# A change to a kernel

A Trainium2 kernel in raw Bass. Each change is traced through the code before it is run; then its result is given, and at the end why.

## The inputs

From the reference program:

~~~python
kernel_name = 'mk_decoder_preln_d2_seqx_r8_c7dfa6'
~~~

The reference program's inputs, by name, type and shape:

~~~text
x: float32 [32, 64, 128]
ctx_1024: float32 [32, 64, 128]
L0_attn_w_qkv: float32 [384, 128]
L0_attn_b_qkv: float32 [384]
L0_attn_ln_gamma: float32 [128]
L0_attn_ln_beta: float32 [128]
L0_xattn_w_q: float32 [128, 128]
L0_xattn_b_q: float32 [128]
L0_xattn_w_k: float32 [32, 128]
L0_xattn_b_k: float32 [32]
L0_xattn_w_v: float32 [32, 128]
L0_xattn_b_v: float32 [32]
L0_xattn_w_o: float32 [128, 128]
L0_xattn_b_o: float32 [128]
L0_ffn_gate_w: float32 [8, 128]
L0_ffn_lb_bias: float32 [8]
L0_ffn_expert_gate_w: float32 [8, 64, 128]
L0_ffn_expert_up_w: float32 [8, 64, 128]
L0_ffn_expert_down_w: float32 [8, 128, 64]
L0_ffn_shared_gate_w: float32 [128, 128]
L0_ffn_shared_up_w: float32 [128, 128]
L0_ffn_shared_down_w: float32 [128, 128]
L1_attn_Wkqv: float32 [16, 128, 264]
L1_attn_bkqv: float32 [16, 264]
L1_attn_Wp: float32 [128, 128]
L1_attn_bp: float32 [128]
L1_xattn_Wq: float32 [128, 128]
L1_xattn_bq: float32 [128]
L1_xattn_Wk: float32 [128, 128]
L1_xattn_bk: float32 [128]
L1_xattn_Wv: float32 [128, 128]
L1_xattn_bv: float32 [128]
L1_xattn_Wo: float32 [128, 128]
L1_xattn_bo: float32 [128]
L1_xattn_w1: float32 [64, 3]
L1_xattn_b1: float32 [64]
L1_xattn_w2: float32 [64, 64]
L1_xattn_b2: float32 [64]
L1_xattn_w3: float32 [1, 64]
L1_xattn_b3: float32 [1]
L1_ffn_w1: float32 [512, 128]
L1_ffn_conv_w: float32 [512, 1, 3]
L1_ffn_conv_b: float32 [512]
L1_ffn_w2: float32 [128, 512]
~~~

## The kernel

This version passes the check below. Parts that the changes do not touch are left out, as marked.

~~~python
from collections import namedtuple
from contextlib import ExitStack
import numpy as np
import concourse.bass as bass
from concourse import mybir
F32 = mybir.dt.float32
BF16 = mybir.dt.bfloat16
I32 = mybir.dt.int32
ALU = mybir.AluOpType
ACT = mybir.ActivationFunctionType
AX = mybir.AxisListType
B, S, D = 32, 64, 128
H, DH = 16, 8
P = 128
TILES = B * S // P
PAIRS = TILES // 2
TOK = 2 * P
PB = TOK // S
G = 4
HG = H // G
UNIT = 2 * HG * S
VW = DH + 1
E8, FI = 8, 64
FC = 5
# ... lines 25 to 27 left out
MLP = 64
ROUND = 1.5 * 2.0 ** 23
PACKS = {
    "A": [("ident", P), ("headmask", HG), ("A_wq", D), ("A_wk", D), ("A_wv", D),
          ("A_bq", 1), ("A_bk", 1), ("A_bv", D), ("gamma", 1), ("beta", 1)],
# ... lines 33 to 39 stand in the diff
          ("E_headblk", H), ("E_featsel", 18)],
    "F": [("F_w1", HID), ("F_cw", 3 * HID), ("F_cb", HID), ("F_w2", HC * D)],
# ... lines 42 to 45 left out
    def __init__(self, sem, base=0):
        self.sem, self.base = sem, base
    def at(self, n):
        return self.base + (max(n, 0) if isinstance(n, int) else n)
def offsets():
    at, width = {}, {}
# ... lines 52 to 58 left out
STAGES = "ABCDEF"
def build(nc, x_in, ctx_in, packs_in, out):
    at, width = offsets()
    with ExitStack() as ctx:
        def sb(name, shape, dt=F32):
            return ctx.enter_context(nc.sbuf_tensor(name, shape, dt))
        def sems(stage, names):
            return named({n: Signal(ctx.enter_context(nc.semaphore(f"{stage}_{n}"))) for n in names.split()})
# ... lines 67 to 77 left out
        def bc(ap, axis, n):
            a = ap.unsqueeze(axis)
            shape = list(a.shape)
            shape[axis] = n
            return a.broadcast_to(shape)
        wt = {p: sb(f"w_{p}", [P, n]) for p, n in width.items() if p in STAGES}
        def w(name, rows=P):
            pack, o, n = at[name]
            return wt[pack][0:rows, o:o + n]
        x = sb("x", [P, TILES, D])
        ones = sb("ones", [P, P])
        xm = sb("xm", [P, 2, D])
        xn = sb("xn", [P, 2, D])
# ... lines 91 to 94 left out
        rstd = sb("rstd", [P, 2, 1])
        minus_half = sb("minus_half", [P, 2, 1])
# ... lines 97 to 102 stand in the diff
        shifted = sb("shifted", [P, G, UNIT])
        probs = sb("probs", [P, G, UNIT])
        probsT = sb("probsT", [P, 2, 4, P])
        rsum = sb("rsum", [P, 2, H])
        heads = sb("heads", [P, 2, D])
        headsT = sb("headsT", [P, TOK])
# ... lines 109 to 117 stand in the diff
        ksb = sb("ksb", [P, PB, H])
        squares = sb("squares", [P, G, UNIT])
        fpair = sb("fpair", [P, 3, 2, H])
# ... lines 121 to 132 left out
        score = sb("score", [P, TILES, E8])
# ... lines 134 to 158 left out
        outstep = sb("outstep", [P, 2])
        psS = [ctx.enter_context(nc.psum_tensor(f"psS{i}", [P, 512], F32)) for i in range(2)]
# ... lines 161 to 168 stand in the diff
        loads = {"A": load.A, "B": load.B, "C": load.C, "D": load.D, "E": load.E, "F": load.F}
        init = sems("init", "pool")
        ident = w("ident")
        def pair(t, j):
            return t[:, bass.ds(2 * j, 2), :]
        def tile_of(t, j):
            if isinstance(j, int):
                return lambda a: t[:, 2 * j + a, :]
            return lambda a: t[:, bass.ds(2 * j + a, 1), :].rearrange("p o d -> p (o d)")
        def norm_stats(dve, n, j, src, freed, count):
# ... lines 179 to 191 left out
        def norm_apply(dve, n, j, src, dst, freed, count):
            dve.wait_ge(n.rstd.sem, n.rstd.at(j + 1))
            dve.wait_ge(freed.sem, freed.at(count))
            for a in range(2):
                nc.vector.tensor_scalar(dst[:, a, :], src(a), mv[:, a, 0:1], rstd[:, a, :],
                                        ALU.subtract, ALU.mult).then_inc(n.normed.sem, 1)
        def norm_signals(prefix=""):
            return signals("stats:2 aggr:2 vareps:1 rstd:1 normed:2 xT_ps:1", prefix)
        def attention(st, wst=None, affine=False, cross=False, wide=False, out_proj=True, scale=DH ** -0.5,
                      queries=True, values=True, guard=False):
# ... lines 202 to 243 stand in the diff
            act.wait_ge(a.projected[0].sem, a.projected[0].at(a.projected[1] * j))
            if a.affine:
                nc.scalar.activation(xT[:], psK[:, 0:TOK], ACT.Identity, bias=w("beta"), scale=w("gamma")).then_inc(s.xT.sem, 1)
            else:
# ... lines 248 to 262 stand in the diff
            dve.wait_ge(s.pv.sem, s.pv.at(G * j))
            v = psV[:, 0:PB * 64].rearrange("p (b q d) -> p b q d", b=PB, d=DH)
            bias = w(a.w + "_bv").rearrange("p (e q d) -> p e q d", e=2, d=DH)
            for e in range(2):
# ... lines 267 to 296 stand in the diff
            if a is E1:
                act.wait_ge(e.z.sem, e.z.at(G * j + g - 3))
# ... lines 299 to 301 left out
            nc.scalar.activation(probs[:, g, :], shifted[:, g, :], ACT.Exp, scale=a.scale).then_inc(s.exp.sem, 1)
        def pe_transpose(pe, a, j, g):
# ... lines 304 to 315 stand in the diff
            if g == 0:
                pe.wait_ge(s.v.sem, s.v.at(2 * j + 2))
                pe.wait_ge(s.heads.sem, s.heads.at(j))
            pe.wait_ge(s.pT.sem, s.pT.at(G * j + g + 1))
            for t in range(2):
                for q in range(2):
                    hp = 2 * g + q
                    for b in range(2):
                        last = nc.tensor.matmul(O[64 * b:64 * b + 64, t, 2 * hp:2 * hp + 2, :],
# ... lines 325 to 334 stand in the diff
            for t in range(2):
                ins = nc.vector.tensor_tensor(heads[:, t, :].rearrange("p (h d) -> p h d", h=H), O[:, t, :, 0:DH],
                                              bc(rsum[:, t, :], 2, DH), ALU.mult)
            if not a.guard:
                ins.then_inc(s.heads.sem, 1)
                return
            ins.then_inc(s.nans.sem, 1)
            dve.wait_ge(s.nans.sem, s.nans.at(2 * j + 1))
            nc.vector.tensor_tensor(isnan[:], heads[:], heads[:], ALU.not_equal).then_inc(s.nans.sem, 1)
# ... lines 344 to 358 stand in the diff
        def act_headsT(act, a, j):
# ... lines 360 to 424 stand in the diff
            nc.vector.scalar_tensor_tensor(out=ksb[:], in0=bc(ksum[:], 2, H), scalar=bk64[:], in1=bc(w("E_headblk"), 1, PB),
                                           op0=ALU.add, op1=ALU.mult).then_inc(e.ksb.sem, 1)
        def pe_means(pe, a, j):
# ... lines 428 to 431 left out
            for b in range(PB):
                o = 64 * (b % 2)
                last = nc.tensor.matmul(psO[o:o + 64, (b // 2) * H:(b // 2 + 1) * H], qT[:, b * S:(b + 1) * S], ksb[:, b, :],
# ... lines 435 to 454 left out
        def dve_keep(dve, a, j):
            dve.wait_ge(e.z2.sem, e.z2.at(G * j + G))
            dve.wait_ge(e.z.sem, e.z.at(G * j + G))
            nc.vector.tensor_scalar(feat[:, 2:4, bass.ds(2 * j, 2), :], fpair[:, 1:3, :, :], 1.0, None, ALU.mult).then_inc(e.kept2.sem, 1)
            nc.vector.tensor_scalar(feat[:, 1, bass.ds(2 * j, 2), :].rearrange("p t (g h) -> p t g h", h=HG),
                                    rowmax[:].rearrange("p g t h -> p t g h"), 1.0, None, ALU.mult).then_inc(e.kept.sem, 1)
        def dve_kept_softmax(dve, a, j, g):
            s = a.s
            dve.wait_ge(s.exp.sem, s.exp.at(G * j + g - 3))
            nc.vector.tensor_tensor(shifted[:, g, :].rearrange("p (t h m) -> p t h m", t=2, m=S),
                                    kept[:, bass.ds(2 * j, 2), g * 256:(g + 1) * 256].rearrange("p t (h m) -> p t h m", m=S),
                                    bc(over_t[:, bass.ds(2 * j, 2), HG * g:HG * g + HG], 3, S), ALU.mult).then_inc(s.shift.sem, 1)
        def temperature_dve(dve):
            z, p2, r = feat[:, 2, :, :], feat[:, 3, :, :], fwork[:]
            dve.wait_ge(e.kept.sem, e.kept.at(PAIRS))
# ... lines 470 to 708 left out
        def pe_second(pe, j, t):
# ... lines 710 to 716 left out
            for k in range(HC):
                last = nc.tensor.matmul(psV[:, t * D:(t + 1) * D], hT[:, t, k * P:(k + 1) * P], w2q[:, k * D:(k + 1) * D],
# ... lines 719 to 725 left out
        def dve_second_residual(dve, j, t):
            n = 2 * j + t + 1
            dve.wait_ge(f.out_ps.sem, f.out_ps.at(n))
            dve.wait_ge(f.outstep.sem, f.outstep.at(n))
# ... lines 730 to 745 stand in the diff
                norm_rstd(pool, a.n, j, a.n0.normed, 2 * j + 2)
            else:
                norm_rstd(pool, a.n, j, a.n.normed, 2 * j)
        def sync_context(sp, a):
            def step(j):
                sp.wait_ge(a.projected[0].sem, a.projected[0].at(j))
                sp.dma_start(cT[:], ctx_in[:, bass.ds(j * TOK, TOK)]).then_inc(a.s.ctx.sem, 16)
# ... lines 753 to 756 left out
        def sync_statistics(sp, a):
# ... lines 758 to 767 left out
            sp.dma_start(cT[:], ctx_in[:, 0:TOK]).then_inc(a.s.ctx.sem, 16)
            over_pairs(sp, step, PAIRS - 1)
            step(PAIRS - 1, more=False)
        def over_pairs(eng, step, last):
# ... lines 772 to 900 stand in the diff
        def experts_pe(pe):
            over_pairs(pe, lambda j: pe_hidden(pe, j), PAIRS)
# ... lines 903 to 914 left out
            def step(j, norm=True):
                if norm:
                    dve_stage_norm(dve, cn, j + 1)
                dve_hidden(dve, j)
# ... lines 919 to 941 left out
            def step(i):
                pe_tokens(pe, i + 1)
                for t in range(2):
                    pe_conv(pe, i + 1, t)
                    pe_second(pe, i, t)
# ... lines 947 to 953 left out
            def step(i):
                act_shifts(act, i + 1)
                for t in range(2):
                    act_hiddenT(act, i, t)
                    act_silu(act, i + 1, t)
# ... lines 959 to 967 left out
            def front(i):
                dve_stage_norm(dve, fn, i)
                dve_quantise(dve, i)
            def unit(i):
                for t in range(2):
                    dve_bias(dve, i, t)
                for t in range(2):
                    dve_quantise_hidden(dve, i, t)
# ... lines 976 to 990 left out
        A = attention("A", affine=True, out_proj=False)
        Bx = attention("B", cross=True)
        c, cn = sems("C", "xT logits_ps logits gate_up silu hidden sig route sel tally total_ps wd selmat sel_ps selp shared "
                          "selT mask_ps masked down_ps res"), norm_signals()
        Dw = attention("D", wide=True, scale=D ** -0.5)
        E1 = attention("E1", wst="E", cross=True, values=False, out_proj=False)
# ... lines 997 to 1002 stand in the diff
        block = ctx.enter_context(nc.Block())
        @block.sync
# ... lines 1005 to 1096 left out
def layouts(i):
# ... lines 1098 to 1105 left out
        return np.repeat(v, P, axis=0)
# ... lines 1107 to 1130 left out
    c.update({
# ... lines 1132 to 1136 left out
        "C_first": over(np.arange(E8, 0, -1).astype(f)),
        "C_sel": rows((np.arange(E8)[:, None, None] == 2 * lw[None, :, None] + (r // 64)[None, None, :]).astype(f).reshape(E8, 4 * P)),
# ... lines 1139 to 1145 stand in the diff
        "D_causal": np.where(np.arange(S)[None, :] <= (r % S)[:, None], 0.0, -1e30).astype(f),
    })
# ... lines 1148 to 1181 left out
~~~

## The check

Each version is built for the chip and then run in the instruction-level simulator with its race detector on. The run must end, and the outputs must be finite and agree with the reference within bounds. A version can fail by a data race, a semaphore race, a deadlock, NaN or inf, wrong values, a read of memory that it has not written, or a refusal by the build. The simulator fills memory that was never written with NaN and refuses most reads of bytes that still belong to an earlier tile. The race detector takes semaphore waits and drains, with what follows from them, as order. Queue order serves between TensorE's matmuls and transposes, except in the row-tile case below; on another engine it does not order a compute instruction's write after an earlier compute instruction's read, whatever the distance. It also counts as data races, when nothing orders them, two engines on one PSUM bank and 32-partition quadrant, reads included; two matmuls from different row tiles of one tiling mode into one bank and quadrant; and two Pool instructions in which different Q7 cores both read or both write the same 16 partitions, the cores being counted from each operand's start partition. A wait on an engine's compute instruction covers its earlier compute instructions. Most reads of SBUF or PSUM bytes last written under another tensor's name are refused, padding included.

## Change 1, to the kernel above

~~~diff
--- before.py
+++ after.py
@@ -33,7 +33,7 @@
     "B": [("B_wq", D), ("B_wk", D), ("B_wv", D), ("B_bq", 1), ("B_bk", 1), ("B_bv", D), ("B_wo", D), ("B_bo", D)],
     "C": [("C_gate", E8), ("C_lb", E8), ("C_wg", FC * P), ("C_wu", FC * P), ("C_wd", FC * D),
           ("C_first", E8), ("C_sel", 4 * P)],
-    "D": [("D_wq", H * D), ("D_wk", H * D), ("D_wv", D), ("D_bq", H), ("D_bk", H), ("D_bv", D),
+    "D": [("D_wqT", H * D), ("D_wkT", H * D), ("D_wv", D), ("D_bq", H), ("D_bk", H), ("D_bv", D),
           ("D_wo", D), ("D_bo", D), ("D_causal", S)],
     "E": [("E_wq", D), ("E_wk", D), ("E_wv", D), ("E_bq", 1), ("E_bk", 1), ("E_bv", D), ("E_wo", D), ("E_bo", D),
           ("E_w1", MLP), ("E_b1", 1), ("E_w2", MLP), ("E_b2", 1), ("E_w3", 64), ("E_b3", 1),
@@ -97,6 +97,7 @@
         xT = sb("xT", [P, TOK])
         cT = sb("cT", [P, TOK])
         qT = sb("qT", [P, TOK])
+        keybias = sb("keybias", [P, HG])
         kx = sb("kx", [P, HG, TOK])
         vbd = sb("vbd", [P, PB, H // 2, 2, VW])
         rowmax = sb("rowmax", [P, G, 2, HG])
@@ -109,9 +110,14 @@
         zeros = sb("zeros", [P, 2, D])
         isnan = sb("isnan", [P, 2, D], I32)
         qh = sb("qh", [P, 2, TOK])
-        kh = sb("kh", [P, 2, TOK])
+        biasprod = sb("biasprod", [P, H])
+        rowq = sb("rowq", [P, H])
+        colq = sb("colq", [P, H])
+        rowterm = sb("rowterm", [P, 2, H])
+        cmask = sb("cmask", [P, 2, UNIT])
         big = sb("big", [P, TILES * H * S])
         kept = big[:].rearrange("p (t c) -> p t c", t=TILES)
+        maps = big[:, FC * B * S:FC * B * S + H * D]
         hidden = big[:, 0:FC * B * S].rearrange("p (k n) -> p k n", k=FC)
         ksum = sb("ksum", [P, PB])
         bk64 = sb("bk64", [P, 1])
@@ -161,8 +167,10 @@
         psT = [ctx.enter_context(nc.psum_tensor(f"psT{i}", [P, 512], F32)) for i in range(2)]
         psO = ctx.enter_context(nc.psum_tensor("psO", [P, 512], F32))
         psV = ctx.enter_context(nc.psum_tensor("psV", [P, 512], F32))
+        scorebank = [psS[0], psS[1], None]
         psK = ctx.enter_context(nc.psum_tensor("psK", [P, 512], F32))
         psQ = ctx.enter_context(nc.psum_tensor("psQ", [P, 512], F32))
+        scorebank[2] = psQ
         psTb = [t[:, :].bitcast(BF16) for t in psT]
         O = psO[:, 0:2 * H * VW].rearrange("p (a h v) -> p a h v", a=2, h=H)
         load = sems("load", "x A B C D E F out")
@@ -202,42 +210,56 @@
             n = norm_signals() if queries else None
             n0 = norm_signals("first_") if affine else None
             s = signals(f"shift:{G} exp:{G} "
-                          + ("xT:1 rowmax:4 " + ("q_ps:16 k_ps:16 q:16 k:16 scores:16 " if wide else
-                                                 "q_ps:1 k_ps:1 q:1 k:1 scores:4 ")) * queries
+                          + ("xT:1 rowmax:4 " + ("q_ps:16 q:16 scores:16 row_ps:1 row:1 cmask:4 " if wide else
+                                                 "k_ps:1 q:1 k:4 scores:4 ")) * queries
                           + f"v_ps:1 v:2 tr:{G} pT:{G} pv:{G} recip:1 heads:1 res:1 " * values
                           + "headsT_ps:1 headsT:1 out_ps:1 " * out_proj + "ctx:16 " * cross
                           + f"masked:{G} " * wide + "nans:2 " * guard)
-            projected = (s.v_ps, 1) if values and not wide else (s.k_ps, H if wide else 1)
+            projected = (s.scores, H) if wide else (s.v_ps if values else s.k_ps, 1)
             return named(dict(st=st, w=wst or st, affine=affine, cross=cross, wide=wide, out_proj=out_proj, scale=scale,
-                              queries=queries, values=values, guard=guard, n=n, n0=n0, s=s, projected=projected))
+                              queries=queries, values=values, guard=guard, n=n, n0=n0, s=s, projected=projected,
+                              tbank=(lambda g: 0) if wide else (lambda g: g % 2)))
         def pe_front(pe, a, j):
             n, s = a.n, a.s
-            if a.queries:
-                pe.wait_ge(n.normed.sem, n.normed.at(2 * j + 2))
-                if a.wide:
-                    pe.wait_ge(s.q.sem, s.q.at(H * j))
-                else:
-                    pe.wait_ge(s.k.sem, s.k.at(j))
+            if not a.queries:
+                return
+            pe.wait_ge(n.normed.sem, n.normed.at(2 * j + 2))
+            if a.wide:
+                pe.wait_ge(s.q.sem, s.q.at(H * j))
+            else:
+                pe.wait_ge(s.k.sem, s.k.at(HG * j))
+            if a is E1:
+                pe.wait_ge(e.ksum.sem, e.ksum.at(j))
+            for t in range(2):
+                last = nc.tensor.transpose(psK[:, t * P:(t + 1) * P], xn[:, t, :], ident)
+            last.then_inc(n.xT_ps.sem, 1)
+            pe.wait_ge(s.xT.sem, s.xT.at(j + 1))
+            if a.wide:
+                pe.wait_ge(s.pT.sem, s.pT.at(G * (j - 1)))
+                pe.wait_ge(s.row.sem, s.row.at(j))
                 for t in range(2):
-                    last = nc.tensor.transpose(psK[:, t * P:(t + 1) * P], xn[:, t, :], ident)
-                last.then_inc(n.xT_ps.sem, 1)
-                pe.wait_ge(s.xT.sem, s.xT.at(j + 1))
+                    o = psT[0][:, t * H:(t + 1) * H]
+                    nc.tensor.matmul(o, xT[:, t * P:(t + 1) * P], rowq[:], start=True, stop=False)
+                    last = nc.tensor.matmul(o, ones[:], biasprod[:], start=False, stop=True)
+                last.then_inc(s.row_ps.sem, 1)
+                return
+            nc.tensor.matmul(psK[:, 0:TOK], w(a.w + "_wq"), xT[:], start=True, stop=True)
             if a.cross:
                 pe.wait_ge(s.ctx.sem, s.ctx.at(16 * j + 16))
+            nc.tensor.matmul(psK[:, TOK:2 * TOK], w(a.w + "_wk"), (cT if a.cross else xT)[:], start=True,
+                             stop=True).then_inc(s.k_ps.sem, 1)
+        def pe_value_projection(pe, a, j):
+            s = a.s
+            pe.wait_ge(s.v.sem, s.v.at(2 * j))
             if a.out_proj:
                 pe.wait_ge(s.res.sem, s.res.at(j - 1))
-            src = cT if a.cross else xT
-            if a.queries and not a.wide:
-                pe.wait_ge(s.q.sem, s.q.at(j))
-                nc.tensor.matmul(psQ[:, 0:TOK], w(a.w + "_wq"), xT[:], start=True, stop=True).then_inc(s.q_ps.sem, 1)
-                nc.tensor.matmul(psK[:, TOK:2 * TOK], w(a.w + "_wk"), src[:], start=True, stop=True).then_inc(s.k_ps.sem, 1)
-            if a.values:
-                pe.wait_ge(s.v.sem, s.v.at(2 * j))
-                for b in range(PB):
-                    for e in range(2):
-                        last = nc.tensor.matmul(psV[64 * e:64 * e + 64, b * 64:b * 64 + 64], src[:, b * S:(b + 1) * S],
-                                                w(a.w + "_wv")[:, 64 * e:64 * e + 64], start=True, stop=True)
-                last.then_inc(s.v_ps.sem, 1)
+            if a.cross:
+                pe.wait_ge(s.ctx.sem, s.ctx.at(16 * j + 16))
+            for b in range(PB):
+                for e in range(2):
+                    last = nc.tensor.matmul(psV[64 * e:64 * e + 64, b * 64:b * 64 + 64], (cT if a.cross else xT)[:, b * S:(b + 1) * S],
+                                            w(a.w + "_wv")[:, 64 * e:64 * e + 64], start=True, stop=True)
+            last.then_inc(s.v_ps.sem, 1)
         def act_tokens(act, a, j):
             n, s = a.n, a.s
             act.wait_ge(n.xT_ps.sem, n.xT_ps.at(j + 1))
@@ -248,15 +270,18 @@
                 nc.scalar.activation(xT[:], psK[:, 0:TOK], ACT.Copy).then_inc(s.xT.sem, 1)
         def act_queries(act, a, j):
             s = a.s
-            act.wait_ge(s.q_ps.sem, s.q_ps.at(j + 1))
+            act.wait_ge(s.k_ps.sem, s.k_ps.at(j + 1))
             act.wait_ge(s.scores.sem, s.scores.at(G * j))
-            nc.scalar.activation(qT[:], psQ[:, 0:TOK], ACT.Identity, bias=w(a.w + "_bq")).then_inc(s.q.sem, 1)
-        def dve_keys(dve, a, j):
-            s = a.s
-            dve.wait_ge(s.k_ps.sem, s.k_ps.at(j + 1))
-            dve.wait_ge(s.scores.sem, s.scores.at(G * j))
-            nc.vector.scalar_tensor_tensor(out=kx[:], in0=bc(psK[:, TOK:2 * TOK], 1, HG), scalar=w(a.w + "_bk"),
-                                           in1=bc(w("headmask"), 2, TOK), op0=ALU.add, op1=ALU.mult).then_inc(s.k.sem, 1)
+            nc.scalar.activation(qT[:], psK[:, 0:TOK], ACT.Identity, bias=w(a.w + "_bq")).then_inc(s.q.sem, 1)
+        def act_keys(act, a, j):
+            s = a.s
+            if isinstance(j, int) and j == 0:
+                act.wait_ge(kb[a.st].sem, kb[a.st].at(1))
+            act.wait_ge(s.k_ps.sem, s.k_ps.at(j + 1))
+            act.wait_ge(s.scores.sem, s.scores.at(G * j))
+            for h in range(HG):
+                nc.scalar.activation(kx[:, h, :], psK[:, TOK:2 * TOK], ACT.Identity, bias=keybias[:, h:h + 1],
+                                     scale=w("headmask")[:, h:h + 1]).then_inc(s.k.sem, 1)
         def dve_values(dve, a, j):
             s = a.s
             dve.wait_ge(s.v_ps.sem, s.v_ps.at(j + 1))
@@ -267,30 +292,35 @@
                 r = slice(64 * e, 64 * e + 64)
                 nc.vector.tensor_tensor(vbd[r, :, :, e, 0:DH], v[r, :, :, :], bc(bias[r, e, :, :], 1, PB),
                                         ALU.add).then_inc(s.v.sem, 1)
-        def pe_scores(pe, a, j, g):
-            s = a.s
-            if g == 0:
+        def pe_scores(pe, a, j, units):
+            s = a.s
+            if 0 in units:
                 pe.wait_ge(s.q.sem, s.q.at(j + 1))
-                pe.wait_ge(s.k.sem, s.k.at(j + 1))
-            pe.wait_ge(s.shift.sem, s.shift.at(G * j + g - 1))
-            r = slice(32 * g, 32 * g + 32)
+                pe.wait_ge(s.k.sem, s.k.at(HG * j + HG))
+            pe.wait_ge(s.shift.sem, s.shift.at(G * j + max(units[-1] - 2, 0)))
             for b in range(PB):
-                o = 64 * (b % 2)
-                last = nc.tensor.matmul(psS[g % 2][o:o + 64, (b // 2) * 256:(b // 2) * 256 + 256],
-                                        qT[r, b * S:(b + 1) * S], kx[r, :, b * S:(b + 1) * S], start=True, stop=True)
-            last.then_inc(s.scores.sem, 1)
-        def dve_softmax(dve, a, j, g):
-            s = a.s
+                for g in units:
+                    r, o = slice(32 * g, 32 * g + 32), 64 * (b % 2)
+                    last = nc.tensor.matmul(scorebank[g % 3][o:o + 64, (b // 2) * 256:(b // 2) * 256 + 256],
+                                            qT[r, b * S:(b + 1) * S], kx[r, :, b * S:(b + 1) * S], start=True, stop=True)
+                    if b == PB - 1:
+                        last.then_inc(s.scores.sem, 1)
+        def dve_rowmax(dve, a, j, g):
+            s = a.s
+            if a is E1 and g == 0:
+                dve.wait_ge(e.kept.sem, e.kept.at(j))
             dve.wait_ge(s.scores.sem, s.scores.at(G * j + g + 1))
-            sc = psS[g % 2][:, :].rearrange("p (r m) -> p r m", m=S)
-            mx = rowmax[:, g, :, :].rearrange("p t h -> p (t h)")
-            nc.vector.tensor_reduce(mx, sc, AX.X, ALU.max).then_inc(s.rowmax.sem, 1)
+            nc.vector.tensor_reduce(rowmax[:, g, :, :].rearrange("p t h -> p (t h)"),
+                                    scorebank[g % 3][:, :].rearrange("p (r m) -> p r m", m=S), AX.X, ALU.max).then_inc(s.rowmax.sem, 1)
+        def dve_shift(dve, a, j, g):
+            s = a.s
             dve.wait_ge(s.rowmax.sem, s.rowmax.at(G * j + g + 1))
             dve.wait_ge(s.exp.sem, s.exp.at(G * j + g - 3))
             if a is E1:
                 dve.wait_ge(e_stored[g].sem, e_stored[g].at(16 * j))
-            nc.vector.tensor_tensor(shifted[:, g, :].rearrange("p (r m) -> p r m", m=S), sc, bc(mx, 2, S),
-                                    ALU.subtract).then_inc(s.shift.sem, 1)
+            nc.vector.tensor_tensor(shifted[:, g, :].rearrange("p (r m) -> p r m", m=S),
+                                    scorebank[g % 3][:, :].rearrange("p (r m) -> p r m", m=S),
+                                    bc(rowmax[:, g, :, :].rearrange("p t h -> p (t h)"), 2, S), ALU.subtract).then_inc(s.shift.sem, 1)
         def act_exp(act, a, j, g):
             s = a.s
             act.wait_ge(s.shift.sem, s.shift.at(G * j + g + 1))
@@ -304,12 +334,12 @@
             s = a.s
             pe.wait_ge(s.exp.sem, s.exp.at(G * j + g + 1))
             for k in range(4):
-                last = nc.tensor.transpose(psT[g % 2][:, k * P:(k + 1) * P], probs[:, g, k * P:(k + 1) * P], ident)
+                last = nc.tensor.transpose(psT[a.tbank(g)][:, k * P:(k + 1) * P], probs[:, g, k * P:(k + 1) * P], ident)
             last.then_inc(s.tr.sem, 1)
         def act_probsT(act, a, j, g):
             s = a.s
             act.wait_ge(s.tr.sem, s.tr.at(G * j + g + 1))
-            nc.scalar.activation(probsT[:, g % 2, :, :].rearrange("p k n -> p (k n)"), psT[g % 2][:, :],
+            nc.scalar.activation(probsT[:, g % 2, :, :].rearrange("p k n -> p (k n)"), psT[a.tbank(g)][:, :],
                                  ACT.Copy).then_inc(s.pT.sem, 1)
         def pe_values(pe, a, j, g):
             s = a.s
@@ -325,10 +355,12 @@
                                                 probsT[:, g % 2, 2 * t + q, 64 * b:64 * b + 64],
                                                 vbd[:, 2 * t + b, hp, :, :], start=True, stop=True)
             last.then_inc(s.pv.sem, 1)
-        def dve_heads(dve, a, j):
+        def dve_reciprocal(dve, a, j):
             s = a.s
             dve.wait_ge(s.pv.sem, s.pv.at(G * j + G))
             nc.vector.reciprocal(rsum[:, :, :], O[:, :, :, DH]).then_inc(s.recip.sem, 1)
+        def dve_heads(dve, a, j):
+            s = a.s
             dve.wait_ge(s.recip.sem, s.recip.at(j + 1))
             if a.out_proj:
                 dve.wait_ge(s.headsT_ps.sem, s.headsT_ps.at(j))
@@ -344,15 +376,18 @@
             dve.wait_ge(s.nans.sem, s.nans.at(2 * j + 2))
             nc.vector.memset(carrier[:], 0.0)
             nc.vector.copy_predicated(heads[:], isnan[:], zeros[:]).then_inc(s.heads.sem, 1)
+        def pe_headsT(pe, a, j, more=True):
+            s = a.s
+            pe.wait_ge(s.heads.sem, s.heads.at(j + 1))
+            pe.wait_ge(s.v.sem, s.v.at(2 * j + (4 if more else 2)))
+            for t in range(2):
+                last = nc.tensor.transpose(psV[:, TOK + t * P:TOK + (t + 1) * P], heads[:, t, :], ident)
+            last.then_inc(s.headsT_ps.sem, 1)
         def pe_out(pe, a, j):
             s = a.s
-            pe.wait_ge(s.heads.sem, s.heads.at(j + 1))
-            for t in range(2):
-                last = nc.tensor.transpose(psQ[:, t * P:(t + 1) * P], heads[:, t, :], ident)
-            last.then_inc(s.headsT_ps.sem, 1)
             pe.wait_ge(s.headsT.sem, s.headsT.at(j + 1))
             for t in range(2):
-                o = psQ[:, TOK + t * D:TOK + (t + 1) * D]
+                o = psV[:, TOK + t * D:TOK + (t + 1) * D]
                 nc.tensor.matmul(o, headsT[:, t * P:(t + 1) * P], w(a.w + "_wo"), start=True, stop=False)
                 last = nc.tensor.matmul(o, ones[0:1, 0:P], w(a.w + "_bo")[0:1, :], start=False, stop=True)
             last.then_inc(s.out_ps.sem, 1)
@@ -360,65 +395,97 @@
             s = a.s
             act.wait_ge(s.headsT_ps.sem, s.headsT_ps.at(j + 1))
             act.wait_ge(s.out_ps.sem, s.out_ps.at(j))
-            nc.scalar.activation(headsT[:], psQ[:, 0:TOK], ACT.Copy).then_inc(s.headsT.sem, 1)
+            nc.scalar.activation(headsT[:], psV[:, TOK:2 * TOK], ACT.Copy).then_inc(s.headsT.sem, 1)
         def dve_residual(dve, a, j):
             s = a.s
             if a.out_proj:
                 dve.wait_ge(s.out_ps.sem, s.out_ps.at(j + 1))
-                add = psQ[:, TOK:2 * TOK].rearrange("p (t d) -> p t d", t=2)
+                add = psV[:, TOK:2 * TOK].rearrange("p (t d) -> p t d", t=2)
             else:
                 dve.wait_ge(s.heads.sem, s.heads.at(j + 1))
                 add = heads[:]
             nc.vector.tensor_tensor(pair(x, j), add, pair(x, j), ALU.add).then_inc(s.res.sem, 1)
+        slots = [psK[:, 0:TOK], psQ[:, 0:TOK], psT[1][:, 0:TOK]]
+        def maps_dve(dve):
+            nc.vector.tensor_tensor(biasprod[:], w("D_bq"), w("D_bk"), ALU.mult).then_inc(d.maps.sem, 1)
+            dve.wait_ge(d.maps_ps.sem, d.maps_ps.at(1))
+            nc.vector.tensor_copy(rowq[:], psV[:, 0:H]).then_inc(d.maps.sem, 1)
+            nc.vector.tensor_copy(colq[:], psV[:, H:2 * H]).then_inc(d.maps.sem, 1)
+        def maps_pe(pe):
+            if "C" in STAGES:
+                pe.wait_ge(c.res.sem, c.res.at(PAIRS))
+            for h in range(H):
+                col = slice(h * D, (h + 1) * D)
+                nc.tensor.matmul(psV[:, h:h + 1], w("D_wqT")[:, col], w("D_bk")[:, h:h + 1], start=True, stop=True)
+                last = nc.tensor.matmul(psV[:, H + h:H + h + 1], w("D_wkT")[:, col], w("D_bq")[:, h:h + 1], start=True, stop=True)
+            last.then_inc(d.maps_ps.sem, 1)
+            for k in range(4):
+                for h in range(4 * k, 4 * k + 4):
+                    col = slice(h * D, (h + 1) * D)
+                    last = nc.tensor.matmul(mapbank[k][:, (h - 4 * k) * D:(h - 4 * k + 1) * D], w("D_wqT")[:, col], w("D_wkT")[:, col],
+                                            start=True, stop=True)
+                last.then_inc(d.maps_ps.sem, 1)
+            pe.wait_ge(d.maps.sem, d.maps.at(3))
+            pe.wait_ge(d.inplace.sem, d.inplace.at(4))
+        def maps_act(act):
+            for k in range(4):
+                act.wait_ge(d.maps_ps.sem, d.maps_ps.at(k + 2))
+                nc.scalar.activation(maps[:, k * 512:(k + 1) * 512], mapbank[k][:, :], ACT.Copy).then_inc(d.inplace.sem, 1)
+            act.wait_ge(d.maps.sem, d.maps.at(3))
         def pe_wide_scores(pe, a, j, g):
             s = a.s
             def project(h):
-                pe.wait_ge(s.q.sem, s.q.at(H * j + h))
-                nc.tensor.matmul(psK[:, 0:TOK], w("D_wq")[:, h * D:(h + 1) * D], xT[:], start=True, stop=True).then_inc(s.q_ps.sem, 1)
-                pe.wait_ge(s.k.sem, s.k.at(H * j + h))
-                nc.tensor.matmul(psQ[:, 0:TOK], w("D_wk")[:, h * D:(h + 1) * D], xT[:], start=True, stop=True).then_inc(s.k_ps.sem, 1)
+                pe.wait_ge(s.q.sem, s.q.at(H * j + max(h - 2, 0)))
+                nc.tensor.matmul(slots[h % 3], maps[:, h * D:(h + 1) * D], xT[:], start=True, stop=True).then_inc(s.q_ps.sem, 1)
             def score(h):
                 pe.wait_ge(s.q.sem, s.q.at(H * j + h + 1))
-                pe.wait_ge(s.k.sem, s.k.at(H * j + h + 1))
                 if h == HG * g:
                     pe.wait_ge(s.masked.sem, s.masked.at(G * j + g - 1))
                 for b in range(PB):
                     o, c = 64 * (b % 2), (b // 2) * 256 + (h % HG) * S
                     last = nc.tensor.matmul(psS[g % 2][o:o + 64, c:c + S], qh[:, h % 2, b * S:(b + 1) * S],
-                                            kh[:, h % 2, b * S:(b + 1) * S], start=True, stop=True)
+                                            xT[:, b * S:(b + 1) * S], start=True, stop=True)
                 last.then_inc(s.scores.sem, 1)
-            project(HG * g)
-            for h in range(HG * g + 1, HG * g + HG):
-                project(h)
-                score(h - 1)
-            score(HG * g + HG - 1)
-        def act_wide_queries(act, a, j, g):
-            s = a.s
+            if g == 0:
+                project(0)
             for h in range(HG * g, HG * g + HG):
+                if h + 1 < H:
+                    project(h + 1)
+                score(h)
+        def act_wide_queries(act, a, j, heads_):
+            s = a.s
+            for h in heads_:
                 act.wait_ge(s.q_ps.sem, s.q_ps.at(H * j + h + 1))
                 act.wait_ge(s.scores.sem, s.scores.at(H * j + h - 1))
-                nc.scalar.activation(qh[:, h % 2, :], psK[:, 0:TOK], ACT.Identity, bias=w("D_bq")[:, h:h + 1]).then_inc(s.q.sem, 1)
-        def dve_wide_keys(dve, a, j, g):
-            s = a.s
-            for h in range(HG * g, HG * g + HG):
-                dve.wait_ge(s.k_ps.sem, s.k_ps.at(H * j + h + 1))
-                dve.wait_ge(s.scores.sem, s.scores.at(H * j + h - 1))
-                nc.vector.tensor_scalar(kh[:, h % 2, :], psQ[:, 0:TOK], w("D_bk")[:, h:h + 1], None, ALU.add).then_inc(s.k.sem, 1)
+                nc.scalar.activation(qh[:, h % 2, :], slots[h % 3], ACT.Identity, bias=colq[:, h:h + 1]).then_inc(s.q.sem, 1)
+        def act_rowterm(act, a, j):
+            s = a.s
+            act.wait_ge(s.row_ps.sem, s.row_ps.at(j + 1))
+            act.wait_ge(s.cmask.sem, s.cmask.at(G * j))
+            nc.scalar.activation(rowterm[:].rearrange("p t h -> p (t h)"), psT[0][:, 0:2 * H], ACT.Copy).then_inc(s.row.sem, 1)
+        def pool_cmask(pool, a, j):
+            s = a.s
+            pool.wait_ge(s.row.sem, s.row.at(j + 1))
+            for g in range(G):
+                pool.wait_ge(s.masked.sem, s.masked.at(G * j + g - 1))
+                nc.gpsimd.tensor_tensor(cmask[:, g % 2, :].rearrange("p (t h m) -> p t h m", t=2, m=S),
+                                        bc(bc(w("D_causal"), 1, HG), 1, 2),
+                                        bc(rowterm[:, :, HG * g:HG * g + HG], 3, S), ALU.add).then_inc(s.cmask.sem, 1)
         def dve_wide_softmax(dve, a, j, g):
             s = a.s
             sh = shifted[:, g, :].rearrange("p (r m) -> p r m", m=S)
             mx = rowmax[:, g, :, :].rearrange("p t h -> p (t h)")
             dve.wait_ge(s.scores.sem, s.scores.at(H * j + HG * g + HG))
+            dve.wait_ge(s.cmask.sem, s.cmask.at(G * j + g + 1))
             dve.wait_ge(s.exp.sem, s.exp.at(G * j + g - 3))
-            nc.vector.tensor_tensor(sh, psS[g % 2][:, :].rearrange("p (r m) -> p r m", m=S), bc(w("D_causal"), 1, 2 * HG),
-                                    ALU.add).then_inc(s.masked.sem, 1)
+            nc.vector.tensor_tensor(shifted[:, g, :], psS[g % 2][:, :], cmask[:, g % 2, :], ALU.add).then_inc(s.masked.sem, 1)
             dve.wait_ge(s.masked.sem, s.masked.at(G * j + g + 1))
             nc.vector.tensor_reduce(mx, sh, AX.X, ALU.max).then_inc(s.rowmax.sem, 1)
             dve.wait_ge(s.rowmax.sem, s.rowmax.at(G * j + g + 1))
             nc.vector.tensor_tensor(sh, sh, bc(mx, 2, S), ALU.subtract).then_inc(s.shift.sem, 1)
         def dve_keysum(dve, a, j):
             s = a.s
-            dve.wait_ge(s.k_ps.sem, s.k_ps.at(j + 1))
+            dve.wait_ge(s.k.sem, s.k.at(HG * j + HG))
             nc.vector.tensor_reduce(ksum[:], psK[:, TOK:2 * TOK].rearrange("p (b m) -> p b m", m=S), AX.X, ALU.add).then_inc(e.ksum.sem, 1)
             dve.wait_ge(e.ksum.sem, e.ksum.at(j + 1))
             dve.wait_ge(e.mean_ps.sem, e.mean_ps.at(j))
@@ -730,16 +797,20 @@
             tile = tile_of(x, j)(t)
             nc.vector.scalar_tensor_tensor(out=tile, in0=psV[:, t * D:(t + 1) * D], scalar=outstep[:, t:t + 1], in1=tile,
                                            op0=ALU.mult, op1=ALU.add).then_inc(f.res.sem, 1)
+        def dve_norm_stats(dve, a, j):
+            n = a.n0 if a.affine else a.n
+            norm_stats(dve, n, j, tile_of(x, j), a.n.rstd, j)
+        def dve_norm_plain(dve, a, j):
+            norm_apply(dve, a.n0, j, tile_of(x, j), xm, a.n.normed, 2 * j)
+            dve.wait_ge(a.n0.normed.sem, a.n0.normed.at(2 * j + 2))
+            norm_stats(dve, a.n, j, lambda t: xm[:, t, :], a.n0.rstd, j + 1)
+        def dve_norm_apply(dve, a, j):
+            norm_apply(dve, a.n, j, (lambda t: xm[:, t, :]) if a.affine else tile_of(x, j), xn, a.n.xT_ps, j)
         def dve_norm(dve, a, j):
+            dve_norm_stats(dve, a, j)
             if a.affine:
-                norm_stats(dve, a.n0, j, tile_of(x, j), a.n.rstd, j)
-                norm_apply(dve, a.n0, j, tile_of(x, j), xm, a.n.normed, 2 * j)
-                dve.wait_ge(a.n0.normed.sem, a.n0.normed.at(2 * j + 2))
-                norm_stats(dve, a.n, j, lambda t: xm[:, t, :], a.n0.rstd, j + 1)
-                norm_apply(dve, a.n, j, lambda t: xm[:, t, :], xn, a.n.xT_ps, j)
-            else:
-                norm_stats(dve, a.n, j, tile_of(x, j), a.n.rstd, j)
-                norm_apply(dve, a.n, j, tile_of(x, j), xn, a.n.xT_ps, j)
+                dve_norm_plain(dve, a, j)
+            dve_norm_apply(dve, a, j)
         def pool_norm(pool, a, j):
             if a.affine:
                 norm_rstd(pool, a.n0, j, a.n.normed, 2 * j)
@@ -772,129 +843,254 @@
             step(0)
             with eng.Fori(1, last) as i:
                 step(i)
+        def over_bodies(eng, step):
+            step(0, before=False)
+            with eng.Fori(1, PAIRS - 2) as i:
+                step(i)
+            step(PAIRS - 2, tokens=False)
+            step(PAIRS - 1, tokens=False, scores=False)
         def attention_pe(pe, a):
-            scores = pe_wide_scores if a.wide else pe_scores
-            def step(i):
-                pe_front(pe, a, i + 1)
+            def step(i, before=True, tokens=True, scores=True):
+                before = before and a.out_proj
+                queries = scores and a.queries
+                if queries:
+                    pe_scores(pe, a, i + 1, (0, 1, 2))
+                if before:
+                    pe_headsT(pe, a, i - 1)
+                pe_transpose(pe, a, i, 0)
+                pe_transpose(pe, a, i, 1)
+                if before:
+                    pe_out(pe, a, i - 1)
+                pe_values(pe, a, i, 0)
+                if queries:
+                    pe_scores(pe, a, i + 1, (3,))
+                pe_transpose(pe, a, i, 2)
+                pe_values(pe, a, i, 1)
+                pe_transpose(pe, a, i, 3)
+                if scores:
+                    pe_value_projection(pe, a, i + 1)
+                pe_values(pe, a, i, 2)
+                pe_values(pe, a, i, 3)
+                if tokens:
+                    pe_front(pe, a, i + 2)
+            def wide_step(i, before=True, tokens=True, scores=True):
+                pe.wait_ge(a.s.row.sem, a.s.row.at(i + 2 if scores else PAIRS))
+                if before:
+                    pe_headsT(pe, a, i - 1)
                 for g in range(G):
                     pe_transpose(pe, a, i, g)
-                    if a.queries:
-                        scores(pe, a, i + 1, g)
+                    if scores:
+                        pe_wide_scores(pe, a, i + 1, g)
+                    if before and g == 0:
+                        pe_out(pe, a, i - 1)
+                    if scores and g == 2:
+                        pe_value_projection(pe, a, i + 1)
                     pe_values(pe, a, i, g)
-                if a.out_proj:
-                    pe_out(pe, a, i)
+                if tokens:
+                    pe_front(pe, a, i + 2)
+            if a.wide:
+                maps_pe(pe)
             pe_front(pe, a, 0)
-            if a.queries:
+            if a.wide:
                 for g in range(G):
-                    scores(pe, a, 0, g)
-            over_pairs(pe, step, PAIRS - 1)
-            for g in range(G):
-                pe_transpose(pe, a, PAIRS - 1, g)
-                pe_values(pe, a, PAIRS - 1, g)
+                    pe_wide_scores(pe, a, 0, g)
+            elif a.queries:
+                pe_scores(pe, a, 0, (0, 1, 2))
+                pe_scores(pe, a, 0, (3,))
+            pe_value_projection(pe, a, 0)
+            pe_front(pe, a, 1)
+            over_bodies(pe, wide_step if a.wide else step)
             if a.out_proj:
+                pe_headsT(pe, a, PAIRS - 1, more=False)
                 pe_out(pe, a, PAIRS - 1)
         def attention_act(act, a):
             def front(i):
                 if a.queries:
                     act_tokens(act, a, i)
-                    if not a.wide:
+                    if a.wide:
+                        act_rowterm(act, a, i)
+                    else:
                         act_queries(act, a, i)
-            def unit(i, g):
-                if a.wide:
-                    act_wide_queries(act, a, i, g)
-                act_exp(act, a, i, g)
-            def step(i):
-                front(i + 1)
-                for g in range(G):
-                    act_probsT(act, a, i, g)
-                    unit(i + 1, g)
-                if a.out_proj:
-                    act_headsT(act, a, i)
+                        act_keys(act, a, i)
+            def step(i, before=True, tokens=True, scores=True):
+                wide = scores and a.wide
+                if before and a.out_proj:
+                    act_headsT(act, a, i - 1)
+                act_probsT(act, a, i, 0)
+                if wide:
+                    act_wide_queries(act, a, i + 1, range(0, 4))
+                act_probsT(act, a, i, 1)
+                if wide:
+                    act_wide_queries(act, a, i + 1, range(4, 7))
+                if scores:
+                    act_exp(act, a, i + 1, 0)
+                if wide:
+                    act_wide_queries(act, a, i + 1, range(7, 8))
+                act_probsT(act, a, i, 2)
+                if wide:
+                    act_wide_queries(act, a, i + 1, range(8, 11))
+                if scores:
+                    act_exp(act, a, i + 1, 1)
+                if wide:
+                    act_wide_queries(act, a, i + 1, range(11, 12))
+                act_probsT(act, a, i, 3)
+                if wide:
+                    act_wide_queries(act, a, i + 1, range(12, 15))
+                if scores:
+                    act_exp(act, a, i + 1, 2)
+                if wide:
+                    act_wide_queries(act, a, i + 1, range(15, 16))
+                if tokens:
+                    front(i + 2)
+                if scores:
+                    act_exp(act, a, i + 1, 3)
+            if a.wide:
+                maps_act(act)
             front(0)
+            if a.wide:
+                act_wide_queries(act, a, 0, range(0, H))
             for g in range(G):
-                unit(0, g)
-            over_pairs(act, step, PAIRS - 1)
-            for g in range(G):
-                act_probsT(act, a, PAIRS - 1, g)
+                if g == 3:
+                    front(1)
+                act_exp(act, a, 0, g)
+            over_bodies(act, step)
             if a.out_proj:
                 act_headsT(act, a, PAIRS - 1)
         def attention_dve(dve, a):
-            def front(i):
-                if a.queries and not a.wide:
-                    dve_keys(dve, a, i)
-            def unit(i, g):
+            def softmax(i, after_first, after_second):
                 if a.wide:
-                    dve_wide_keys(dve, a, i, g)
-                    dve_wide_softmax(dve, a, i, g)
+                    dve_wide_softmax(dve, a, i, 0)
+                    after_first()
+                    dve_wide_softmax(dve, a, i, 1)
+                    after_second()
+                    dve_wide_softmax(dve, a, i, 2)
+                    dve_wide_softmax(dve, a, i, 3)
                 elif a.queries:
-                    dve_softmax(dve, a, i, g)
+                    dve_rowmax(dve, a, i, 0)
+                    dve_rowmax(dve, a, i, 1)
+                    dve_shift(dve, a, i, 0)
+                    after_first()
+                    dve_rowmax(dve, a, i, 2)
+                    dve_shift(dve, a, i, 1)
+                    dve_rowmax(dve, a, i, 3)
+                    dve_shift(dve, a, i, 2)
+                    after_second()
+                    dve_shift(dve, a, i, 3)
                 else:
-                    dve_kept_softmax(dve, a, i, g)
-            def step(i, norm=True):
-                front(i + 1)
-                if norm and a.queries:
-                    dve_norm(dve, a, i + 2)
-                for g in range(G):
-                    unit(i + 1, g)
-                dve_values(dve, a, i + 1)
+                    dve_kept_softmax(dve, a, i, 0)
+                    after_first()
+                    dve_kept_softmax(dve, a, i, 1)
+                    dve_kept_softmax(dve, a, i, 2)
+                    dve_kept_softmax(dve, a, i, 3)
+            def step(i, before=True, tokens=True, scores=True):
+                tokens = tokens and a.queries
+                def residual(j):
+                    if before and a.out_proj:
+                        dve_residual(dve, a, j)
+                def after_first():
+                    if tokens and a.affine:
+                        dve_norm_plain(dve, a, i + 2)
+                    elif tokens:
+                        dve_norm_apply(dve, a, i + 2)
+                    if not a.wide:
+                        residual(i - 1)
+                def after_second():
+                    if tokens and a.affine:
+                        dve_norm_apply(dve, a, i + 2)
+                    if a.wide:
+                        residual(i - 1)
+                if tokens:
+                    dve_norm_stats(dve, a, i + 2)
+                if scores:
+                    softmax(i + 1, after_first, after_second)
+                if before and not scores:
+                    residual(i - 1)
+                dve_reciprocal(dve, a, i)
+                if scores:
+                    dve_values(dve, a, i + 1)
                 dve_heads(dve, a, i)
-                dve_residual(dve, a, i)
+                if not a.out_proj:
+                    dve_residual(dve, a, i)
+            if a.wide:
+                maps_dve(dve)
+            if a.st in kb:
+                nc.vector.tensor_scalar(keybias[:], w("headmask"), w(a.w + "_bk"), None, ALU.mult).then_inc(kb[a.st].sem, 1)
             if a.queries:
                 dve_norm(dve, a, 0)
                 dve_norm(dve, a, 1)
-            front(0)
+            softmax(0, lambda: None, lambda: None)
             dve_values(dve, a, 0)
-            for g in range(G):
-                unit(0, g)
-            over_pairs(dve, step, PAIRS - 2)
-            step(PAIRS - 2, norm=False)
-            dve_heads(dve, a, PAIRS - 1)
-            dve_residual(dve, a, PAIRS - 1)
+            over_bodies(dve, step)
+            if a.out_proj:
+                dve_residual(dve, a, PAIRS - 1)
             dve.wait_ge(a.s.res.sem, a.s.res.at(PAIRS))
         def attention_pool(pool, a):
-            over_pairs(pool, lambda j: pool_norm(pool, a, j), PAIRS)
+            def step(j):
+                pool_norm(pool, a, j)
+            def wide_step(j):
+                pool_cmask(pool, a, j)
+                pool_norm(pool, a, j + 2)
+            if not a.queries:
+                return
+            if a.wide:
+                pool.wait_ge(loads["D"].sem, loads["D"].at(16))
+                pool_norm(pool, a, 0)
+                pool_norm(pool, a, 1)
+                over_pairs(pool, wide_step, PAIRS - 2)
+                pool_cmask(pool, a, PAIRS - 2)
+                pool_cmask(pool, a, PAIRS - 1)
+            else:
+                over_pairs(pool, step, PAIRS)
         def statistics_pe(pe, a):
             def step(i, front=True):
+                pe_scores(pe, a, i, (0, 1, 2))
                 pe_means(pe, a, i)
-                for g in range(G):
-                    if g == 2 and front:
-                        pe_front(pe, a, i + 1)
-                    pe_scores(pe, a, i, g)
+                pe_scores(pe, a, i, (3,))
+                if front:
+                    pe_front(pe, a, i + 1)
             pe_front(pe, a, 0)
             over_pairs(pe, step, PAIRS - 1)
             step(PAIRS - 1, front=False)
         def statistics_act(act, a):
-            def step(i, front=True):
+            def front(i):
+                act_tokens(act, a, i)
+                act_queries(act, a, i)
+                act_keys(act, a, i)
+            def step(i, more=True):
                 for g in range(G):
-                    if g == 2 and front:
-                        act_tokens(act, a, i + 1)
+                    if g == 3 and more:
+                        front(i + 1)
                     act_exp(act, a, i, g)
                     act_squares(act, a, i, g)
-                if front:
-                    act_queries(act, a, i + 1)
-            act_tokens(act, a, 0)
-            act_queries(act, a, 0)
+            front(0)
             over_pairs(act, step, PAIRS - 1)
-            step(PAIRS - 1, front=False)
+            step(PAIRS - 1, more=False)
         def statistics_dve(dve, a):
-            def front(i):
-                dve_keysum(dve, a, i)
-                dve_keys(dve, a, i)
             def step(i, more=2):
+                if more > 1:
+                    dve_norm_stats(dve, a, i + 2)
+                dve_rowmax(dve, a, i, 0)
+                dve_rowmax(dve, a, i, 1)
+                dve_shift(dve, a, i, 0)
+                dve_rowmax(dve, a, i, 2)
+                dve_shift(dve, a, i, 1)
+                if more > 1:
+                    dve_norm_apply(dve, a, i + 2)
+                dve_sums(dve, a, i, 0)
+                dve_rowmax(dve, a, i, 3)
+                dve_shift(dve, a, i, 2)
+                dve_sums(dve, a, i, 1)
+                dve_shift(dve, a, i, 3)
                 dve_means(dve, a, i)
-                for g in range(G):
-                    dve_softmax(dve, a, i, g)
-                    if g:
-                        dve_sums(dve, a, i, g - 1)
-                dve_sums(dve, a, i, G - 1)
+                if more > 0:
+                    dve_keysum(dve, a, i + 1)
+                dve_sums(dve, a, i, 2)
+                dve_sums(dve, a, i, 3)
                 dve_keep(dve, a, i)
-                if more > 0:
-                    front(i + 1)
-                if more > 1:
-                    dve_norm(dve, a, i + 2)
+            nc.vector.tensor_scalar(keybias[:], w("headmask"), w(a.w + "_bk"), None, ALU.mult).then_inc(kb[a.st].sem, 1)
             dve_norm(dve, a, 0)
             dve_norm(dve, a, 1)
-            front(0)
+            dve_keysum(dve, a, 0)
             over_pairs(dve, step, PAIRS - 2)
             step(PAIRS - 2, more=1)
             step(PAIRS - 1, more=0)
@@ -997,6 +1193,10 @@
         E2 = attention("E2", wst="E", cross=True, queries=False, scale=1.0, guard=True)
         e = sems("E", "bk64 ksum ksb mean_ps mean sq z z2 kept kept2 var feat_ps feats h_ps h logt_ps logt inv_t v "
                       "stored0 stored1 stored2 stored3")
+        kb_sems = sems("keybias", "A B E1")
+        kb = {"A": kb_sems.A, "B": kb_sems.B, "E1": kb_sems.E1}
+        d = sems("D", "maps_ps maps inplace")
+        mapbank = [psS[0], psS[1], psT[0], psT[1]]
         e_stored = [e.stored0, e.stored1, e.stored2, e.stored3]
         f, fn = sems("F", "wstep wsum wsum_ps weights edges amax astep ainv xi clip xq xs h_ps biased silu hmax hstep hinv outstep "
                           "hr hclip hi hT_ps hT out_ps res"), norm_signals()
@@ -1139,7 +1339,7 @@
     })
     kqv, bkqv = i["L1_attn_Wkqv"], i["L1_attn_bkqv"]
     c.update({
-        "D_wk": kqv[:, :, 0:D].transpose(1, 0, 2).reshape(D, H * D), "D_wq": kqv[:, :, D:2 * D].transpose(1, 0, 2).reshape(D, H * D),
+        "D_wkT": kqv[:, :, 0:D].transpose(2, 0, 1).reshape(D, H * D), "D_wqT": kqv[:, :, D:2 * D].transpose(2, 0, 1).reshape(D, H * D),
         "D_wv": even_odd(kqv[:, :, 2 * D:].transpose(1, 0, 2).reshape(D, D)),
         "D_bk": bkqv[:, 0:D].T, "D_bq": bkqv[:, D:2 * D].T, "D_bv": over(even_odd(bkqv[:, 2 * D:].reshape(1, D))),
         "D_wo": i["L1_attn_Wp"], "D_bo": over(i["L1_attn_bp"]),
~~~

### Trace

1. Diff, in order.
- The D pack gets transposed maps `D_wqT`/`D_wkT`.
- New SBUF: `keybias`, `biasprod`, `rowq`, `colq`, `rowterm`, `cmask`; `kh` goes. `maps` views `big`.
- `scorebank` = psS[0], psS[1], psQ.
- Signal specs: `k:4`, no `q_ps` when narrow; wide gets `row_ps`, `row`, `cmask` and `projected` = scores ×16.
- `pe_front` is split from `pe_value_projection`; keys move from DVE to ACT (`act_keys`).
- `pe_scores` takes units; softmax splits into rowmax and shift.
- Wide transposes use psT[0] only; reciprocal is split off; headsT and out move to psV[256:512].
- D folds Wq·Wkᵀ into `maps`, with three projection slots and a Pool mask.
- The norm is split; the attention schedules of PE, ACT and DVE are rewritten with `over_bodies`; E1 statistics are reordered; semaphores `kb` and `d` are added.

2. Values in D. `D_wqT` is [out, h, in], so `matmul(mapbank, wqT, wkT)` gives Wq·Wkᵀ. `slots` then holds (Wq Wkᵀ)ᵀx, and `colq` = Wk·bq is added on evacuation. The product with xT covers the q·k and bq·k terms. `rowq` = Wq·bk plus the `ones`×`biasprod` sum bq·bk gives a per-query row term. Its partition is token 64*(b%2)+q of tile t, which is also the score layout. Adding it to the causal mask completes the expansion.

3. Who writes `maps`? Columns 10240..12287 of `big` (size 16384) lie above `hidden`, which ends at 5·2048 = 10240. ACT copies four banks; PE ends the setup with `d.inplace.at(4)` and `d.maps.at(3)`. ACT waits `maps.at(3)` before `colq`. `maps_ps` reaches 1 after the vectors and 5 after the banks, and ACT waits 2..5. All agree. E's later use of `big` follows D's last residual.

4. Semaphore totals. `k:4`: `act_keys` increments HG=4 times. Wide q 16, scores 16, cmask 4, row 1, row_ps 1 each match their loops. `res`, `v`, `heads` and `recip` keep one increment group per pair, pair 7 included.

5. Narrow score banks. Units 0, 1, 2 are row tiles 0, 32, 64, interleaved per b. Do different row tiles meet in a bank? They go to psS[0], psS[1], psQ. Unit 3 (row tile 96) reuses psS[0] after `shift.at(G*j + 1)`, when unit 0 has been read. The next pair waits `shift.at(G*j)`, every earlier shift. No meeting is left open.

6. psK. `pe_front(j)` waits `k.at(HG*j)`; ACT runs queries before keys, and a wait on the key covers the query read. In E1, DVE `dve_keysum` also reads psK, but only after `k.at(HG*j + HG)`, and `pe_front` adds `ksum.at(j)`. ACT and DVE do not share the bank at once, the collision the Trainium skill's PSUM page describes.

7. psV now has v in the lower half and headsT/out in the upper, one bank. `pe_headsT(j)` waits `v.at(2j+4)`, so `dve_values(j+1)` has read; at the end it waits 16, the full count. `pe_out` waits `headsT`. `pe_value_projection(i+1)` waits `res.at(i)`, covering residual i-1. The final headsT(7) follows residual(6), because DVE does that before `heads` 8. Each start clears the bank's written-bits, yet each two-matmul group ends before another opens.

8. probs path, narrow. PE order is transpose 0, 1, values 0, transpose 2, values 1, transpose 3, values 2, 3. Transpose 2 overwrites psT[0] after values 0 waited pT(0); `probsT` slot 0 is rewritten after tr(2), which follows values 0. Wide: psT[0] each time, with values g-1 between, which waited pT. The row matmul waits `pT.at(G*(j-1))` and `row.at(j)`, and the next body waits `row.at(i+2)`; at i=6 and i=7 that is 8, the last value.

9. Projection slots. h=0, 1, 2 wait q=16j; h=3 waits q 16j+1, head 0 read. h=15 waits 16j+13, covering head 12. `qh[h%2]` waits scores h-1, so head h-2 is scored. xT is rewritten only after `xT_ps`, which PE posts after every earlier score and value projection.

10. Pool mask. Pool waits the D load, `row.at(j+1)`, and `masked.at(G*j+g-1)`, that is, g-2 consumed. `act_rowterm(j)` waits `cmask.at(G*j)`. Operands are SBUF only, legal for GPSIMD. DVE adds one PSUM and one SBUF tensor, also legal.

11. Could wide deadlock? Prologue: ACT has all 16 queries, exp 0..2, front(1), exp 3. front(1) needs cmask 4, which needs masked 2, so DVE units 0 and 1; PE reaches `pe_front(1)` without exp 3. Middle i=3: ACT exp(4,0) after queries 4..6 needs scores 0..3, already issued; PE `project(8)` needs q of head 5. Value projection waits residual 2, which DVE does after unit 1 and whose `pe_out` follows scores of g=0. Pool norm(5) precedes cmask(4), and DVE issues stats(5) before softmax(4). It progresses.

12. Narrow and E1 order. DVE `norm_apply(i+2)` needs `xT_ps` of pair i+1: PE issued it in the previous body, and in E1 after unit 3, which needs only shift 0. In E1 those transposes precede the context wait, so even a context load behind the stores of pair i does not loop. `sync_statistics` is left out and is not judged.

13. Same-engine overwrites. `rsum`: `reciprocal(i)` waits pv, behind PE's `heads.at(i)`. `rowmax`: `scores` follows `shift`. `heads` without projection: the wait on `recip` covers residual i-1. `keybias`: each rewrite follows the previous stage's final res wait, and ACT waits `kb` at j=0.

14. Space. `cmask` 4096 plus small ones, less `kh` 2048, grows SBUF by about 2.4 KiB per partition; the total cannot be formed. PSUM stays at eight banks.

15. Weighing. No step left an open access. The riskiest is psV shared by value projection, headsT and out, closed by `pe.wait_ge(s.v.sem, s.v.at(2 * j + (4 if more else 2)))` together with `res.at(j - 1)`. Remaining doubt lies in left-out lines. The forecast is a pass.

Verdict before the run: it passes the check (chance of passing: 77 in 100).

### Result

The version failed with a data race.

~~~text
RaceCondition: Single-core race (core 0)
WRITE(shifted) without proper synchronization with prior op READ(shifted) that updates E_stored0 to 128, but this WRITE only waited on E_stored0 >= 112. The prior op is SDMA packets on HWDGE queue of SP (qSPDynamicHW) engines 0,1,2,3,4,5,6,7,8,9,10,11,12,13,14,15 (#51 on engine 0).
Prior Instruction I-151 :  SP DMACopy wait:S[shift]>=125 out=[dt.float32@big_set+14336:[[16384, 128], [1024, 2], [1, 256]]] in=[dt.float32@shifted_set:[[2048, 128], [256, 2], [1, 256]]] queue=qSPDynamicHW mode=Copy oob_is_err=True cce_op=AluOpType.bypass single_packet=False ant_dge_precooked=False  update:S[E_stored0]+=16
Current Instruction I-3195 : DVE TensorTensor wait:S[exp]>=128 out=[dt.float32@shifted_set:[[2048, 128], [1, 512]]] in=[dt.float32@big_set:[[16384, 128], [1024, 2], [1, 256]], dt.float32@over_t_set:[[256, 128], [16, 2], [1, 4], [0, 64]]] op=AluOpType.mult  update:S[shift]++1
~~~

## Trying a fix

The write is E2's first `dve_kept_softmax`, g = 0: `exp` at 128 is the base left by 32 counts each from A, B, D and E1. The prior read is the SP store of pair 7, g = 0, from `shifted` to `kept`, which brings E_stored0 to 128. E1's `dve_shift` waits only `e_stored[g].at(16 * j)`, so 112 at j = 7. Before the change, `dve_values(dve, a, 0)` stood before the first units; its `v_ps` wait, behind PE's `ctx` wait, likely carried the stores' completion through SP. The change runs `softmax(0, ...)` first. DVE needs all four final counts, 16 * 8 = 128, before any E2 softmax; g = 1, 2, 3 have the same gap, and later reads of `kept` need those stores as well. One explicit set of waits before the first softmax keeps the new order and rests on no left-out line.

~~~diff
--- before.py
+++ after.py
@@ -1019,4 +1019,7 @@
                 dve_norm(dve, a, 0)
                 dve_norm(dve, a, 1)
+            if not a.queries:
+                for stored in e_stored:
+                    dve.wait_ge(stored.sem, stored.at(16 * PAIRS))
             softmax(0, lambda: None, lambda: None)
             dve_values(dve, a, 0)
~~~

Each of the four store signals ends at 128, so every E1 store has finished reading `shifted` and writing `kept` before E2 touches either. The stores depend only on E1 work, so the waits should close no cycle. Only E2 has `queries=False`, and no buffer is added. The remaining risk is a second missing order in E2 or F, through left-out lines that leaned on the earlier values-first order. A pass is more likely than not. Chance of passing: 77 in 100.

The patched version passed the check.

The run confirms that the added waits clear the reported race; the patched version was not run on a chip. The patch cures the fault and keeps the change's order. It orders slightly more than needed: the try's "DVE needs all four final counts, 16 * 8 = 128, before any E2 softmax" is too strong, since unit `g` writes only `shifted[:, g, :]`, reads only its own columns of `kept`, and so needs only the final count of `e_stored[g]`. That SP carried the old order stays a guess at left-out lines.

## Why change 1 failed

The rule comes from the message: a DVE write must be ordered after the SP store that reads the same bytes; a wait for that store's full increment, on DVE itself or carried to it through other waits, gives that order. E2's `exp` wait covers the reads by ACT's `Exp`, not the DMA's. Before the change, the `v_ps` wait stood in front of these writes.

A chip is exposed as well: the Trainium skill's DMA page makes the completion semaphore the ordering available. Actual corruption was not run.

The trace in hindsight. No step visited E2's opening. Step 12 headed itself "Narrow and E1 order" and step 13 listed `rsum`, `rowmax`, `heads` and `keybias`, but not `shifted`, whose readers in E1 include a DMA. The trace thus passed over the swap of `dve_values(dve, a, 0)` and the first softmax in `attention_dve`.

The printed lines raise the question: `dve_shift` waits on `e_stored` before it overwrites `shifted` in E1, and `dve_kept_softmax`, which overwrites the same buffer, waits `s.exp` alone.

Step 15's "No step left an open access" was therefore too broad. In step 14 the listed tensors grow by 4096 + 128 + 3·64 + 16 − 2048 = 2384 bytes, about 2.3 KiB before padding, not 2.4.

To carry over. When a change moves a stage's first write ahead of a call that waits, list every reader of the buffer from the earlier stages, DMA stores included, and check that the waits still in front of the write, direct or through another engine, cover the last read of those bytes.
